# A change to a kernel

A Trainium2 kernel in raw Bass. Each change is traced through the code before it is run; then its result is given, and at the end why.

## The inputs

From the reference program:

~~~python
kernel_name = 'mk_early_fusion_d1_tok_img1024_r4_eeb9f0'
~~~

The reference program's inputs, by name, type and shape:

~~~text
x: float32 [64, 3, 224, 224]
txt: float32 [64, 77, 256]
L0_tok_ln1_g: float32 [768]
L0_tok_ln1_b: float32 [768]
L0_tok_W: float32 [768, 256]
L0_tok_b: float32 [256]
L0_tok_ln2_g: float32 [256]
L0_tok_ln2_b: float32 [256]
L0_attn_Wq: float32 [256, 256]
L0_attn_bq: float32 [256]
L0_attn_Wk: float32 [256, 256]
L0_attn_bk: float32 [256]
L0_attn_Wv: float32 [256, 256]
L0_attn_bv: float32 [256]
L0_attn_Wo: float32 [256, 256]
L0_attn_bo: float32 [256]
L0_ffn_W_r: float32 [256, 256]
L0_ffn_W_k: float32 [256, 256]
L0_ffn_W_v: float32 [256, 256]
L0_ffn_mu_r: float32 [256]
L0_ffn_mu_k: float32 [256]
~~~

## The kernel

This version passes the check below. Parts that the changes do not touch are left out, as marked.

~~~python
from contextlib import ExitStack
import concourse.bass as bass
from concourse import mybir
F32 = mybir.dt.float32
F32R = mybir.dt.float32r
ALU = mybir.AluOpType
ACT = mybir.ActivationFunctionType
AX = mybir.AxisListType
IMAGES, CH, SIDE = 64, 3, 224
PS = 16
GRID = SIDE // PS
PATCHES = GRID * GRID
HALF = PS // 2
XROWS = 2 * CH * GRID
KCH = 2 * CH
PDIM = KCH * 128
TXT = 77
T = PATCHES + TXT
TP = T + 1
E = 256
HEADS, HD = 16, 16
TT = 91
TILES = T // TT
LASTP = PATCHES - 2 * TT
GT = 8
GROUPS = 36
TG = GT * GROUPS
ROWS = GROUPS // 4
PARTS = [(0, 12), (12, 24), (24, 36)]
OUTS = 4 + 3
AVW = GT * (HD + 1)
QKV = 3 * HD
NQ = HEADS * QKV // 2
EPS = 1e-5
SLOT = 82
AT = dict(
    load=349, xcols=[365, 409, 424], stats=[367, 368, 369, 370, 398, 412, 420], sums=439, x=[408, 423, 428],
    xh=[410, 428, 438], xl=[425, 434, 442], tok=[443, 445], yt=[448, 450], stat=444, statc=444, rstd1=452,
    txt=461, y=[452, 453, 454], yn=[453, 455, 456], st2=[454, 457, 458], mv2=460, rstd2=462, hg=[462, 463, 468],
    h=[466, 470, 471], st3=[469, 472, 473], mv3=475, rstd3=478, xn=[482, 483, 485], xt=[486, 487], xnh=[488, 489],
    xnl=[489, 490], hb=535, qkv=[492, 497, 499, 502, 503, 504], qb=[497, 498, 500, 505, 508, 509], qkv_out=[502,
    506, 514], qkv_in=[515, 519, 520], spread=[531, 533, 534, 540, 548, 550, 551, 552], s=[564, 567, 570],
    mx=[567, 574, 581], sub=[570, 577, 583], exp=[572, 583, 586], pt=[580, 588, 591], ptc=[587, 594, 600],
    av=[595, 599, 600], rec=[599, 601, 605], osb=[600, 604, 607], o_out=610, o_in=614, ont=[621, 622], onh=[623,
    625], onl=[628, 629], wo=[631, 639, 640], h2=[638, 643, 646], st4=[645, 647, 648], mv4=650, rstd4=655, z=[657,
    658, 662], zt=[664, 665], ztc=[666, 667], d=[669, 673], mix=[670, 676, 677, 679], mixh=[675, 677, 678, 690],
    mixl=[682, 683, 684, 694], k=[685, 686], kr=[691, 692], ksq=[697, 703], kah=[702, 709], kal=[705, 715],
    r=[702, 706, 724], rt=[706, 713, 725], val=[716, 723, 726], rv=[724, 739, 742], add=[736, 739, 777], out=[746,
    750, 790])
BANK = dict(
    x=[3, 0, 1], tok=[1, 3], stat=[4], y=[7, 4, 7], xt=[6, 2], qkv=[7, 1, 2, 7, 2, 5], s=[3, 4, 0], pt=[6, 7, 4],
    av=[3, 6, 7], ont=[2, 1], wo=[5, 4, 2], zt=[4, 1], k=[5, 2], r=[4, 4, 7], val=[0, 1, 5])
XCUT = [(0, 5), (5, 10), (10, 14)]
def images(slot, slot_parity, step, offset):
    if (step - offset) % SLOT == 0:
        back = (step - offset) // SLOT
        n = slot + back
        if not isinstance(slot, int) or 0 <= n < IMAGES:
            yield n, (slot_parity + back) % 2
class Signal:
    def __init__(self, ctx, nc, name, per, primed=False, unit=1):
        self.sem = ctx.enter_context(nc.semaphore(name))
        self.per, self.unit = per * unit, unit
        self.base = 2 * self.per if primed else 0
    def wait(self, eng, n, count):
        eng.wait_ge(self.sem, n * self.per + (self.base + count * self.unit))
    def done(self, ins):
        ins.then_inc(self.sem, self.unit)
        return ins
def fusion_kernel(nc, x, txt, ln1_g, ln1_b, tok_w, tok_b, ln2_g, ln2_b, wq, bq, wk, bk, wv, bv, wo, bo,
                  w_r, w_k, w_v, mu_r, mu_k, out):
    with ExitStack() as ctx:
        def sb(name, shape, dt=F32):
            return ctx.enter_context(nc.sbuf_tensor(name, shape, dt))
        def sig(name, per, primed=False, unit=1):
            return Signal(ctx, nc, name, per, primed, unit)
        ident = sb("ident", [128, 128])
        ones = sb("ones", [128, 128])
        rowmask = sb("rowmask", [XROWS, GRID])
        tokmask = sb("tokmask", [128, GT])
        g2b, b2b, c0b, bob = (sb(n, [128, E]) for n in ("g2b", "b2b", "c0b", "bob"))
        bqkv = sb("bqkv", [128, HEADS, QKV])
        mus = sb("mus", [128, 2, 2])
        small = sb("small", [128, 16])
        epst, minus, powt = (small[:, k:k + TILES] for k in (0, 4, 8))
        wtok = sb("wtok", [128, 2, KCH, E], F32R)
        wqkv = sb("wqkv", [128, 2, 2, HEADS * QKV], F32R)
        wmat = {n: sb(n, [128, 2, 2, E], F32R) for n in ("woT", "wrT", "wkfT", "wvfT")}
        xim = sb("xim", [XROWS, HALF * SIDE])
        xcols = sb("xcols", [XROWS, GRID * 128])
        xst = sb("xst", [XROWS, GRID, 6])
        xs = sb("xs", [XROWS, 2, GRID])
        xtmp = sb("xtmp", [XROWS, 2, GRID])
        xspread = sb("xspread", [XROWS, 2, GRID, GRID])
        xT = sb("xT", [128, 2, KCH * GRID, GRID], F32R)
        stat1 = sb("stat1", [TT, TILES, 2])
        var1 = sb("var1", [TT, 2, TILES])
        rstd1 = sb("rstd1", [TT, TILES])
        yT = sb("yT", [128, 2, PATCHES])
        bn2, bn3, bn4 = (sb(n, [TT, TILES, 6]) for n in ("bn2", "bn3", "bn4"))
        mv2, mv3, mv4 = (sb(n, [TT, TILES, 2]) for n in ("mv2", "mv3", "mv4"))
        ve2, ve3, ve4 = (sb(n, [TT, TILES]) for n in ("ve2", "ve3", "ve4"))
        rs2, rs3, rs4 = (sb(n, [TT, TILES]) for n in ("rs2", "rs3", "rs4"))
        nm3, nm4 = (sb(n, [TT, TILES]) for n in ("nm3", "nm4"))
        yxn = sb("yxn", [TT, TILES, E])
        h = sb("h", [TT, TILES, E])
        hb = sb("hb", [TT, 2, TILES, E])
        xnT = sb("xnT", [128, 2, 2, TP], F32R)
# ... lines 109 to 124 left out
        kr = sb("kr", [128, 2, TP])
        kaf = sb("kaf", [128, 2, TP])
        kaT = sb("kaT", [128, 2, 2, TP], F32R)
        r = sb("r", [TT, TILES, E])
        rv = sb("rv", [TT, TILES, E])
        def bank(name):
            return ctx.enter_context(nc.psum_tensor(name, [128, 512], F32))
        banks = [bank(f"bank{i}") for i in range(8)]
        qkv_dram = nc.dram_tensor("qkv_dram", (TG, HEADS, QKV), F32, kind="Internal").ap()
        o_dram = nc.dram_tensor("o_dram", (HEADS, T, HD), F32, kind="Internal").ap()
        raw_in = ctx.enter_context(nc.semaphore("raw_in"))
        prep_pe = ctx.enter_context(nc.semaphore("prep_pe"))
        prep_dve = ctx.enter_context(nc.semaphore("prep_dve"))
        prep_pool = ctx.enter_context(nc.semaphore("prep_pool"))
        ready = ctx.enter_context(nc.semaphore("ready"))
        settled = ctx.enter_context(nc.semaphore("settled"))
        def settle(eng):
            eng.sem_inc(settled, 1)
        x_in = sig("x_in", 2, unit=16)
        txt_in = sig("txt_in", 1, unit=16)
        x_stats = sig("x_stats", 1, True)
        sums_pool = sig("sums_pool", 8, True)
        x_cols = sig("x_cols", 3, True)
        x_tr = sig("x_tr", 3, True)
        x_hi = sig("x_hi", 3)
        x_lo = sig("x_lo", 3)
        stat_pe = sig("stat_pe", 1, True)
        stat_sb = sig("stat_sb", 2)
        rstd1_pool = sig("rstd1_pool", 5, True)
        tok_pe = sig("tok_pe", 2, True)
        yT_sb = sig("yT_sb", 2)
        y_pe = sig("y_pe", 3, True)
        y_sb = sig("y_sb", 3, True)
        st2 = sig("st2", 3)
        mv2_sb = sig("mv2_sb", 3)
        rs2_pool = sig("rs2_pool", 2, True)
        hg = sig("hg", 3)
        h_sb = sig("h_sb", 3, True)
        st3 = sig("st3", 3)
        mv3_sb = sig("mv3_sb", 3)
        rs3_pool = sig("rs3_pool", 4)
# ... lines 166 to 170 left out
        qkv_sb = sig("qkv_sb", 6, True)
        qkv_out = [sig(f"qkv_out{c}", 1, True, unit=16) for c in range(TILES)]
        qkv_in = sig("qkv_in", 3, True, unit=16)
        hb_sb = sig("hb_sb", 1, True)
        kvb_sb = sig("kvb_sb", 8, True)
# ... lines 176 to 183 left out
        o_sb = sig("o_sb", 3, True)
        o_out = sig("o_out", OUTS, True, unit=16)
        on_in = sig("on_in", 1, True, unit=16)
        on_pe = sig("on_pe", 2, True)
        on_hi = sig("on_hi", 2)
# ... lines 189 to 213 left out
        READ = dict(x=x_lo, tok=yT_sb, stat=stat_sb, y=y_sb, xt=xn_lo, qkv=qkv_sb, s=s_sub, pt=pt_sb, av=o_sb,
                    ont=on_lo, wo=h2_sb, zt=zT_sb, k=kr_sb, r=r_tanh, val=rv_sb)
        def step_of(kind, j):
            return AT[kind][j] if isinstance(AT[kind], list) else AT[kind]
        JOBS = sorted(((kind, j) for kind in BANK for j in range(len(BANK[kind]))), key=lambda job: step_of(*job) % SLOT)
        def place(kind, j):
            return banks[BANK[kind][j]]
        block = ctx.enter_context(nc.Block())
        offsets = [o for at in AT.values() for o in (at if isinstance(at, list) else [at])]
        FIRST = max(offsets) // SLOT + 1
        LAST = IMAGES + min(offsets) // SLOT
        LAST -= (LAST - FIRST) % 2
        END = IMAGES + max(offsets) // SLOT
        def slots(eng, body):
            for slot in range(min(offsets) // SLOT, FIRST):
                body(slot, slot % 2)
            with eng.Fori(0, (LAST - FIRST) // 2) as i:
                for u in range(2):
                    body(i * 2 + (FIRST + u), (FIRST + u) % 2)
            for slot in range(LAST, END):
                body(slot, slot % 2)
# ... lines 235 to 239 left out
        WEIGHTS = [wq, wk, wv, wo, w_r, w_k, w_v]
        rawsq = flat[:, 3584:3584 + 7 * 2 * E].rearrange("p (n a e) -> p n a e", n=7, a=2)
        DVE_TOK = KCH + 1 + KCH + 1 + KCH + 2
        RAWS = 4 + 2 + 7 + 2 + 7 + 1
        @block.sync
        def _(sp):
            with nc.allow_non_contiguous_dma(reason="small vectors, once"):
                for c in range(2):
                    sp.dma_start(lnt[:, 3 * c:3 * c + 3], ln1_g[384 * c:384 * c + 384].rearrange("(p c) -> p c", c=CH)).then_inc(raw_in, 16)
                    sp.dma_start(lnt[:, 6 + 3 * c:9 + 3 * c], ln1_b[384 * c:384 * c + 384].rearrange("(p c) -> p c", c=CH)).then_inc(raw_in, 16)
                for s, v in ((0, mu_k), (1, mu_r)):
                    sp.dma_start(mus[:, s, :], v.rearrange("(k p) -> p k", p=128)).then_inc(raw_in, 16)
                for dst, v in ((g2b[:, :], ln2_g), (b2b[:, :], ln2_b), (c0b[:, :], tok_b), (bob[:, :], bo),
                               (bnat[:, 0, :], bq), (bnat[:, 1, :], bk), (bnat[:, 2, :], bv)):
                    sp.dma_start(dst, v.rearrange("(a e) -> a e", a=1).broadcast_to((128, E))).then_inc(raw_in, 16)
            for half in range(2):
                sp.dma_start(raw[:, 3 * half:3 * half + 3, :],
                             tok_w[384 * half:384 * half + 384, :].rearrange("(p c) e -> p c e", c=CH)).then_inc(raw_in, 16)
            for n, w in enumerate(WEIGHTS):
                sp.dma_start(rawsq[:, n, :, :], w.rearrange("(a p) e -> p a e", p=128)).then_inc(raw_in, 16)
            sp.wait_ge(prep_pool, 1)
            sp.dma_start(qkv_dram[T:TG, :, :].rearrange("t i j -> t (i j)"), qkvt[0:TG - T, 0, :]).then_inc(raw_in, 16)
            def after(signal, n, count):
                signal.wait(sp, n, count)
                settle(sp)
            def body(slot, par):
                for s in range(SLOT):
                    for n, p in images(slot, par, s, AT["load"]):
                        after(x_cols, n - 1, 3)
                        after(x_stats, n - 1, 1)
                        for half in range(2):
                            src = x[bass.ds(n, 1), :, :, :].rearrange("b c (i r) w -> (b c i) (r w)", r=PS)
                            x_in.done(sp.dma_start(xim[half * 42:half * 42 + 42, :],
                                                   src[:, half * HALF * SIDE:(half + 1) * HALF * SIDE]))
                    for n, p in images(slot, par, s, AT["txt"]):
                        after(hb_sb, n - 1, 1)
                        after(xn_sb, n - 1, 3)
                        txt_in.done(sp.dma_start(h[LASTP:TT, 2, :], txt[bass.ds(n, 1), :, :].rearrange("b t e -> (b t) e")))
                    for c in range(TILES):
                        for n, p in images(slot, par, s, AT["qkv_out"][c]):
                            after(qkv_sb, n, 2 * c + 2)
                            if c == 0:
                                after(qkv_in, n - 1, 3)
                            qkv_out[c].done(sp.dma_start(qkv_dram[TT * c:TT * c + TT, :, :].rearrange("t i j -> t (i j)"), qkvt[:, c, :]))
                    for c in range(TILES):
                        for n, p in images(slot, par, s, AT["qkv_in"][c]):
                            g0, g1 = TT * c // GT, TT * (c + 1) // GT if c < 2 else GROUPS
                            after(qkv_out[c], n, 1)
                            if c == 0:
                                after(kvb_sb, n - 1, 8)
                                after(s_pe, n - 1, 3)
                            qkv_in.done(sp.dma_start(qkv[:, g0:g1, :], qkv_dram[GT * g0:GT * g1, :, :].rearrange("(g t) i j -> (t i) g j", t=GT)))
                    for n, p in images(slot, par, s, AT["o_out"]):
                        after(o_sb, n, 3)
                        after(on_in, n - 1, 1)
                        full = T // (4 * GT)
                        dst = o_dram[:, 0:4 * GT * full, :].rearrange("q (b j t) d -> q j b (t d)", b=full, j=4)
                        for j in range(4):
                            o_out.done(sp.dma_start(dst[:, j, :, :], osb[32 * j:32 * j + HEADS, 0:full, :]))
                        for j in range(OUTS - 4):
                            t0 = GT * (4 * full + j)
                            t1 = min(t0 + GT, T)
                            o_out.done(sp.dma_start(o_dram[:, t0:t1, :].rearrange("q t d -> q (t d)"),
                                                    osb[32 * j:32 * j + HEADS, full, 0:HD * (t1 - t0)]))
                    for n, p in images(slot, par, s, AT["o_in"]):
                        after(o_out, n, OUTS)
                        after(on_pe, n - 1, 2)
                        rows = o_dram.rearrange("q t d -> (q t d)").rearrange("(c p e) -> p c e", c=TILES, e=E)
                        on_in.done(sp.dma_start(on[:, :, :], rows))
                    for c in range(TILES):
                        for n, p in images(slot, par, s, AT["out"][c]):
                            after(out_sb, n, c + 1)
                            if c == 0:
                                after(out_dma, n - 1, 3)
                            o = out[bass.ds(n, 1), :, :].rearrange("b t e -> (b t) e")
                            out_dma.done(sp.dma_start(o[TT * c:TT * c + TT, :], h2[:, p, c, :]))
            slots(sp, body)
            out_dma.wait(sp, IMAGES - 1, 3)
            qkv_in.wait(sp, IMAGES - 1, 3)
            on_in.wait(sp, IMAGES - 1, 1)
        @block.gpsimd
        def _(pool):
            def prep(ins):
                ins.then_inc(prep_pool, 1)
# ... lines 324 to 352 left out
            def rsqrt(n, mv, ve, rs, done, nm=None):
                done.done(nc.gpsimd.tensor_tensor(ve[:, :], mv[:, :, 1], epst[0:TT, :], ALU.add))
                done.wait(pool, n, 1)
                done.done(nc.gpsimd.tensor_tensor(rs[:, :], ve[:, :], powt[0:TT, :], ALU.pow))
                if nm is not None:
                    done.done(nc.gpsimd.tensor_tensor(nm[:, :], mv[:, :, 0], minus[0:TT, :], ALU.mult))
                    done.wait(pool, n, 3)
                    done.done(nc.gpsimd.tensor_tensor(nm[:, :], nm[:, :], rs[:, :], ALU.mult))
            def body(slot, par):
                for s in range(SLOT):
                    for n, p in images(slot, par, s, AT["sums"]):
                        me, mo, ve, vo = (xst[:, :, k] for k in (1, 4, 2, 5))
                        x_stats.wait(pool, n, 1)
                        stat_pe.wait(pool, n - 1, 1)
                        sums_pool.done(nc.gpsimd.tensor_tensor(xs[:, 0, :], me, mo, ALU.add))
# ... lines 368 to 440 left out
        def _(dve):
            V = nc.vector
            count = [0]
            def prep(ins):
                ins.then_inc(prep_dve, 1)
                count[0] += 1
                return count[0]
# ... lines 448 to 466 left out
            for n in range(len(WEIGHTS)):
                scale = {0: HD ** -0.5, 6: 0.5}.get(n, 1.0)
                dve.wait_ge(prep_pe, 3 + n)
                for k in range(2):
                    src = banks[n % 2][:, E * k:E * k + E]
                    if n < 3:
                        src = src.rearrange("p (h d) -> p d h", d=HD) if n < 2 else src.rearrange("p (h d) -> p h d", d=HD)
                        hi, lo = (wqkv[:, a, k, :].rearrange("p (i c) -> p i c", c=QKV)[:, :, HD * n:HD * n + HD] for a in range(2))
                    else:
                        hi, lo = (wmat[("woT", "wrT", "wkfT", "wvfT")[n - 3]][:, a, k, :] for a in range(2))
                    c = prep(V.tensor_scalar(hi, src, scale, None, ALU.mult))
                    dve.wait_ge(prep_dve, c)
                    c = prep(V.scalar_tensor_tensor(out=lo, in0=src, scalar=scale, in1=hi.bitcast(F32),
                                                    op0=ALU.mult, op1=ALU.subtract))
            for n in range(3):
                src = bnat[:, n, :].rearrange("p (h d) -> p d h", d=HD) if n < 2 else bnat[:, n, :].rearrange("p (h d) -> p h d", d=HD)
                c = prep(V.tensor_scalar(bqkv[:, :, HD * n:HD * n + HD], src, HD ** -0.5 if n == 0 else 1.0, None, ALU.mult))
            dve.wait_ge(prep_dve, c)
            dve.wait_ge(prep_pool, 22)
            c = prep(V.tensor_copy(kvb[:, :, :, 2 * HD], tokmask[:, :].unsqueeze(1).broadcast_to((128, GROUPS, GT))))
            dve.wait_ge(prep_dve, c)
            dve.sem_inc(ready, 1)
            def aggregate(n, c, bn, st, mv, mv_sb, rows=TT):
                st.wait(dve, n, c + 1)
                settle(dve)
                mv_sb.done(V.bn_aggr(mv[0:rows, c, :], bn[0:rows, c, :]))
            def body(slot, par):
                for s in range(SLOT):
# ... lines 495 to 502 left out
                            mx_sb.wait(dve, n, part + 1)
                            pt_pe.wait(dve, n - 1, part + 1)
                            s_sub.done(V.tensor_tensor(probs[:, r0:r1, :, :].rearrange("p b t k -> p (b t) k"), sc,
                                                       mx[:, GT * r0:GT * r1].unsqueeze(2).broadcast_to((128, GT * (r1 - r0), HD)), ALU.subtract))
                        val = place("av", part)[:, 0:GT * (r1 - r0) * (HD + 1)].rearrange("p (t d) -> p t d", d=HD + 1)
                        for n, p in images(slot, par, s, AT["rec"][part]):
                            av_pe.wait(dve, n, part + 1)
                            rsum_sb.done(V.reciprocal(rsum[:, GT * r0:GT * r1].unsqueeze(2), val[:, :, HD:HD + 1]))
                        for n, p in images(slot, par, s, AT["osb"][part]):
                            av_pe.wait(dve, n, part + 1)
                            rsum_sb.wait(dve, n, part + 1)
                            o_out.wait(dve, n - 1, OUTS)
                            o_sb.done(V.tensor_tensor(osb[:, r0:r1, :].rearrange("p b (t d) -> p (b t) d", d=HD),
                                                      val[:, :, 0:HD],
                                                      rsum[:, GT * r0:GT * r1].unsqueeze(2).broadcast_to((128, GT * (r1 - r0), HD)), ALU.mult))
                    for k in range(7):
                        for n, p in images(slot, par, s, AT["stats"][k]):
                            if k == 0:
                                x_in.wait(dve, n, 2)
                                sums_pool.wait(dve, n - 1, 4)
                            for w in (2 * k, 2 * k + 1):
                                last = V.bn_stats(xst[:, w, :], xim[:, :].rearrange("p (r w) -> p r w", w=SIDE)[:, :, PS * w:PS * w + PS])
                            if k == 6:
                                x_stats.done(last)
                    for job, (w0, w1) in enumerate(XCUT):
                        for n, p in images(slot, par, s, AT["xl"][job]):
                            x_hi.wait(dve, n, job + 1)
                            src = place("x", job)[:, 0:XROWS * (w1 - w0)].rearrange("p (w j) -> p j w", j=XROWS)
                            x_lo.done(V.tensor_tensor(xT[:, 1, :, w0:w1], src, xT[:, 0, :, w0:w1].bitcast(F32), ALU.subtract))
                    for n, p in images(slot, par, s, AT["statc"]):
                        stat_pe.wait(dve, n, 1)
                        rstd1_pool.wait(dve, n - 1, 5)
                        src = place("stat", 0)
                        stat_sb.done(V.tensor_copy(stat1[:, 0:2, :], src[0:TT, 0:4].rearrange("p (c s) -> p c s", s=2)))
                        stat_sb.done(V.tensor_copy(stat1[0:LASTP, 2, :], src[0:LASTP, 4:6]))
                    for c in range(TILES):
                        rows = TT if c < 2 else LASTP
                        for n, p in images(slot, par, s, AT["yn"][c]):
                            y_pe.wait(dve, n, c + 1)
                            rstd1_pool.wait(dve, n, 5)
                            xn_pe.wait(dve, n - 1, 2)
                            y_sb.done(V.scalar_tensor_tensor(out=yxn[0:rows, c, :], in0=place("y", c)[0:rows, 0:E],
                                                             scalar=rstd1[0:rows, c:c + 1], in1=c0b[0:rows, :], op0=ALU.mult, op1=ALU.add))
                        for n, p in images(slot, par, s, AT["st2"][c]):
                            y_sb.wait(dve, n, c + 1)
                            st2.done(V.bn_stats(bn2[0:rows, c, :], yxn[0:rows, c, :]))
                        for n, p in images(slot, par, s, AT["mv2"]):
                            rs2_pool.wait(dve, n - 1, 2)
                            aggregate(n, c, bn2, st2, mv2, mv2_sb, rows)
                    for c in range(TILES):
                        rows = TT if c < 2 else LASTP
                        for n, p in images(slot, par, s, AT["hg"][c]):
                            mv2_sb.wait(dve, n, c + 1)
                            hg.done(V.scalar_tensor_tensor(out=yxn[0:rows, c, :], in0=yxn[0:rows, c, :], scalar=mv2[0:rows, c, 0:1],
                                                           in1=g2b[0:rows, :], op0=ALU.subtract, op1=ALU.mult))
                        for n, p in images(slot, par, s, AT["h"][c]):
                            rs2_pool.wait(dve, n, 2)
                            hb_sb.wait(dve, n - 1, 1)
                            xn_sb.wait(dve, n - 1, 3)
                            hg.wait(dve, n, c + 1)
                            h_sb.done(V.scalar_tensor_tensor(out=h[0:rows, c, :], in0=yxn[0:rows, c, :], scalar=rs2[0:rows, c:c + 1],
                                                             in1=b2b[0:rows, :], op0=ALU.mult, op1=ALU.add))
                    for c in range(TILES):
                        for n, p in images(slot, par, s, AT["st3"][c]):
                            h_sb.wait(dve, n, c + 1)
                            if c == 2:
                                txt_in.wait(dve, n, 1)
                            st3.done(V.bn_stats(bn3[:, c, :], h[:, c, :]))
                        for n, p in images(slot, par, s, AT["mv3"]):
                            aggregate(n, c, bn3, st3, mv3, mv3_sb)
# ... lines 573 to 576 left out
                    for job in range(6):
                        for n, p in images(slot, par, s, AT["qb"][job]):
                            c, half = job // 2, job % 2
                            qkv_pe.wait(dve, n, job + 1)
                            if half == 0:
                                qkv_out[c].wait(dve, n - 1, 1)
# ... lines 583 to 588 left out
                    for c in range(TILES):
# ... lines 590 to 595 left out
                        for n, p in images(slot, par, s, AT["st4"][c]):
                            h2_sb.wait(dve, n, c + 1)
                            st4.done(V.bn_stats(bn4[:, c, :], h2[:, p, c, :]))
                        for n, p in images(slot, par, s, AT["mv4"]):
                            rs4_pool.wait(dve, n - 1, 4)
# ... lines 601 to 617 left out
        def _(act):
            A = nc.scalar
            act.wait_ge(ready, 1)
            def body(slot, par):
                for s in range(SLOT):
                    for t in range(GT):
                        for n, p in images(slot, par, s, AT["spread"][t]):
                            if t == 0:
                                qkv_in.wait(act, n, 3)
                                av_pe.wait(act, n - 1, 3)
                            kvb_sb.done(A.activation(kvb[:, :, t, 0:2 * HD], qkv[:, :, HD:QKV], ACT.Copy, scale=tokmask[:, t:t + 1]))
                    for part, (g0, g1) in enumerate(PARTS):
                        r0, r1 = g0 // 4, g1 // 4
                        for n, p in images(slot, par, s, AT["exp"][part]):
                            s_sub.wait(act, n, part + 1)
                            p_exp.done(A.activation(probs[:, r0:r1, :, :], probs[:, r0:r1, :, :], ACT.Exp))
                        for n, p in images(slot, par, s, AT["ptc"][part]):
                            pt_pe.wait(act, n, part + 1)
                            av_pe.wait(act, n - 1, part + 1)
                            pt_sb.done(A.activation(probsT[:, r0:r1, :], place("pt", part)[:, 0:128 * (r1 - r0)], ACT.Copy))
                    for job, (w0, w1) in enumerate(XCUT):
                        for n, p in images(slot, par, s, AT["xcols"][job]):
                            if job == 0:
                                x_in.wait(act, n, 2)
                                x_tr.wait(act, n - 1, 3)
                            x_cols.done(A.activation(
                                xcols[:, 128 * w0:128 * w1].rearrange("p (w r q) -> p w r q", r=HALF, q=PS),
                                xim[:, :].rearrange("p (r w q) -> p w r q", r=HALF, q=PS)[:, w0:w1, :, :], ACT.Copy))
                        for n, p in images(slot, par, s, AT["xh"][job]):
                            x_tr.wait(act, n, job + 1)
                            if job == 0:
                                tok_pe.wait(act, n - 1, 2)
                            src = place("x", job)[:, 0:XROWS * (w1 - w0)].rearrange("p (w j) -> p j w", j=XROWS)
                            x_hi.done(A.activation(xT[:, 0, :, w0:w1], src, ACT.Copy))
                    for m in range(2):
                        for n, p in images(slot, par, s, AT["yt"][m]):
                            tok_pe.wait(act, n, m + 1)
                            y_pe.wait(act, n - 1, 3)
                            yT_sb.done(A.activation(yT[:, m, :], place("tok", m)[:, 0:PATCHES], ACT.Copy))
                    for c in range(TILES):
                        for n, p in images(slot, par, s, AT["xn"][c]):
                            rs3_pool.wait(act, n, 4)
                            st2.wait(act, n, 3)
                            h_sb.wait(act, n, 3)
                            txt_in.wait(act, n, 1)
                            xn_pe.wait(act, n - 1, 2)
                            xn_sb.done(A.activation(yxn[:, c, :], h[:, c, :], ACT.Identity, bias=nm3[:, c:c + 1], scale=rs3[:, c:c + 1]))
                    for k in range(2):
                        for n, p in images(slot, par, s, AT["xnh"][k]):
                            xn_pe.wait(act, n, k + 1)
                            qkv_pe.wait(act, n - 1, 6)
                            xn_hi.done(A.activation(xnT[:, 0, k, 0:T], place("xt", k)[:, 0:T], ACT.Copy))
                    for k in range(2):
                        for n, p in images(slot, par, s, AT["onh"][k]):
                            on_pe.wait(act, n, k + 1)
                            wo_pe.wait(act, n - 1, 3)
                            on_hi.done(A.activation(onT[:, 0, k, 0:T], place("ont", k)[:, 0:T], ACT.Copy))
                    for c in range(TILES):
                        for n, p in images(slot, par, s, AT["z"][c]):
# ... lines 677 to 679 left out
                    for k in range(2):
                        for n, p in images(slot, par, s, AT["ztc"][k]):
                            z_pe.wait(act, n, k + 1)
                            mix_sb.wait(act, n - 1, 4)
                            zT_sb.done(A.activation(zT[:, k, 1:TP], place("zt", k)[:, 0:T], ACT.Copy))
                    for j in range(4):
                        for n, p in images(slot, par, s, AT["mixh"][j]):
                            w, k = j // 2, j % 2
                            mix_sb.wait(act, n, j + 1)
                            (r_pe if w else k_pe).wait(act, n - 1, 3 if w else 2)
                            mix_hi.done(A.activation(mixp[:, w, 0, k, :], mixf[:, j, :], ACT.Copy))
                    for m in range(2):
                        for n, p in images(slot, par, s, AT["kr"][m]):
# ... lines 693 to 706 left out
        def _(pe):
            mm, tr = nc.tensor.matmul, nc.tensor.transpose
            def product(psum, left, right):
                terms = [(a, b, k) for k in range(2) for a, b in ((0, 0), (0, 1), (1, 0))]
                for t, (a, b, k) in enumerate(terms):
                    last = mm(psum, left(a, k), right(b, k), start=t == 0, stop=t == len(terms) - 1)
                return last
            def turn(slot, kind, j):
                same = [job for job in JOBS if BANK[job[0]][job[1]] == BANK[kind][j]]
                at = same.index((kind, j)) - 1
                while True:
                    if at < 0:
                        at, slot = at + len(same), slot - 1
                    kind, j = same[at]
                    n = slot - step_of(kind, j) // SLOT
                    if not isinstance(slot, int) or 0 <= n < IMAGES:
                        return READ[kind].wait(pe, n, 2 if kind == "stat" else j + 1)
                    if slot < 0:
                        return
                    at -= 1
            pe.wait_ge(raw_in, RAWS * 16)
            pe.wait_ge(prep_pool, 6)
            pe.wait_ge(prep_dve, KCH)
            for ch in range(KCH):
                last = mm(banks[0][:, 0:E], c0rep[:, ch, :], raw[:, ch, :], start=ch == 0, stop=ch == KCH - 1)
            last.then_inc(prep_pe, 1)
            pe.wait_ge(prep_dve, 2 * KCH + 1)
            for ch in range(KCH):
                last = mm(banks[2][:, 0:E], ones[:, :], raw[:, ch, :], start=ch == 0, stop=ch == KCH - 1)
            last.then_inc(prep_pe, 1)
            for n in range(len(WEIGHTS)):
                if n >= 2:
                    pe.wait_ge(prep_dve, DVE_TOK + 4 * (n - 1))
                for k in range(2):
                    for a in range(2):
                        last = tr(banks[n % 2][:, E * k + 128 * a:E * k + 128 * a + 128], rawsq[:, n, a, 128 * k:128 * k + 128], ident[:, :])
                last.then_inc(prep_pe, 1)
            pe.wait_ge(ready, 1)
            def body(slot, par):
                for s in range(SLOT):
                    for part, (g0, g1) in enumerate(PARTS):
                        for n, p in images(slot, par, s, AT["s"][part]):
                            if part == 0:
                                kvb_sb.wait(pe, n, 8)
                            turn(slot, "s", part)
                            for g in range(g0, g1):
                                row, j = (g - g0) // 4, g % 4
                                last = mm(place("s", part)[32 * j:32 * j + 32, 128 * row:128 * row + 128], qkv[:, g, 0:2 * HD],
                                          kvb[:, g, :, 0:HD], start=True, stop=True)
                            s_pe.done(last)
                        for n, p in images(slot, par, s, AT["pt"][part]):
                            p_exp.wait(pe, n, part + 1)
                            turn(slot, "pt", part)
                            for row in range((g1 - g0) // 4):
                                last = tr(place("pt", part)[:, 128 * row:128 * row + 128],
                                          probs[:, g0 // 4 + row, :, :].rearrange("p t k -> p (t k)"), ident[:, :])
                            pt_pe.done(last)
                        for n, p in images(slot, par, s, AT["av"][part]):
                            pt_sb.wait(pe, n, part + 1)
                            turn(slot, "av", part)
                            for g in range(g0, g1):
                                row, j = (g - g0) // 4, g % 4
                                last = mm(place("av", part)[32 * j:32 * j + 32, AVW * row:AVW * row + AVW], probsT[:, g // 4, 32 * j:32 * j + 32],
                                          kvb[:, g, :, HD:2 * HD + 1], start=True, stop=True)
                            av_pe.done(last)
                    for job, (w0, w1) in enumerate(XCUT):
                        for n, p in images(slot, par, s, AT["x"][job]):
                            x_cols.wait(pe, n, job + 1)
                            turn(slot, "x", job)
                            for w in range(w0, w1):
                                last = tr(place("x", job)[:, XROWS * (w - w0):XROWS * (w - w0) + XROWS],
                                          xcols[:, 128 * w:128 * w + 128], ident[0:XROWS, 0:XROWS])
                            x_tr.done(last)
                    for m in range(2):
                        for n, p in images(slot, par, s, AT["tok"][m]):
                            x_lo.wait(pe, n, 3)
                            turn(slot, "tok", m)
                            terms = [(a, b, ch) for ch in range(KCH) for a, b in ((0, 0), (0, 1), (1, 0))]
                            for t, (a, b, ch) in enumerate(terms):
                                last = mm(place("tok", m)[:, 0:PATCHES], wtok[:, a, ch, 128 * m:128 * m + 128],
                                          xT[:, b, GRID * ch:GRID * ch + GRID, :], start=t == 0, stop=t == len(terms) - 1)
                            tok_pe.done(last)
                    for n, p in images(slot, par, s, AT["stat"]):
                        turn(slot, "stat", 0)
                        sums_pool.wait(pe, n, 8)
                        for c in range(TILES):
                            rows = TT if c < 2 else LASTP
                            for v in range(2):
                                last = mm(place("stat", 0)[0:rows, 2 * c + v:2 * c + v + 1],
                                          xspread[:, v, :, :].rearrange("p i w -> p (i w)")[:, TT * c:TT * c + rows],
                                          ones[0:XROWS, 0:1], start=True, stop=True)
                        stat_pe.done(last)
                    for c in range(TILES):
                        rows = TT if c < 2 else LASTP
                        for n, p in images(slot, par, s, AT["y"][c]):
                            yT_sb.wait(pe, n, 2)
                            turn(slot, "y", c)
                            for m in range(2):
                                last = tr(place("y", c)[0:rows, 128 * m:128 * m + 128], yT[:, m, TT * c:TT * c + rows], ident[:, :])
                            y_pe.done(last)
                    for k in range(2):
                        for n, p in images(slot, par, s, AT["xt"][k]):
                            xn_sb.wait(pe, n, 3)
                            turn(slot, "xt", k)
                            for c in range(TILES):
                                last = tr(place("xt", k)[:, TT * c:TT * c + TT], yxn[:, c, 128 * k:128 * k + 128], ident[0:TT, 0:TT])
                            xn_pe.done(last)
                    for job in range(6):
                        for n, p in images(slot, par, s, AT["qkv"][job]):
                            c, half = job // 2, job % 2
                            xn_lo.wait(pe, n, 2)
                            turn(slot, "qkv", job)
                            qkv_pe.done(product(place("qkv", job)[0:TT, 0:NQ], lambda a, k: xnT[:, a, k, TT * c:TT * c + TT],
                                                lambda b, k: wqkv[:, b, k, NQ * half:NQ * half + NQ]))
                    for k in range(2):
                        for n, p in images(slot, par, s, AT["ont"][k]):
                            on_in.wait(pe, n, 1)
                            turn(slot, "ont", k)
                            for c in range(TILES):
                                last = tr(place("ont", k)[:, TT * c:TT * c + TT], on[:, c, 128 * k:128 * k + 128], ident[0:TT, 0:TT])
                            on_pe.done(last)
                    for c in range(TILES):
                        for n, p in images(slot, par, s, AT["wo"][c]):
                            on_lo.wait(pe, n, 2)
                            turn(slot, "wo", c)
                            wo_pe.done(product(place("wo", c)[0:TT, 0:E], lambda a, k: onT[:, a, k, TT * c:TT * c + TT],
                                               lambda b, k: wmat["woT"][:, b, k, :]))
                    for k in range(2):
                        for n, p in images(slot, par, s, AT["zt"][k]):
                            z_sb.wait(pe, n, 3)
                            turn(slot, "zt", k)
                            for c in range(TILES):
                                last = tr(place("zt", k)[:, TT * c:TT * c + TT], z[:, c, 128 * k:128 * k + 128], ident[0:TT, 0:TT])
                            z_pe.done(last)
                    for m in range(2):
                        for n, p in images(slot, par, s, AT["k"][m]):
                            mix_lo.wait(pe, n, 2)
                            turn(slot, "k", m)
                            k_pe.done(product(place("k", m)[:, 0:TP], lambda a, k: wmat["wkfT"][:, a, k, 128 * m:128 * m + 128],
                                              lambda b, k: mixp[:, 0, b, k, :]))
                    for c in range(TILES):
                        for n, p in images(slot, par, s, AT["r"][c]):
                            mix_lo.wait(pe, n, 4)
                            turn(slot, "r", c)
                            r_pe.done(product(place("r", c)[0:TT, 0:E], lambda a, k: mixp[:, 1, a, k, TT * c:TT * c + TT],
                                              lambda b, k: wmat["wrT"][:, b, k, :]))
                        for n, p in images(slot, par, s, AT["val"][c]):
                            ka_lo.wait(pe, n, 2)
                            turn(slot, "val", c)
                            val_pe.done(product(place("val", c)[0:TT, 0:E], lambda a, k: kaT[:, a, k, TT * c:TT * c + TT],
                                                lambda b, k: wmat["wvfT"][:, b, k, :]))
            slots(pe, body)
INPUTS = ["x", "txt", "L0_tok_ln1_g", "L0_tok_ln1_b", "L0_tok_W", "L0_tok_b", "L0_tok_ln2_g", "L0_tok_ln2_b",
          "L0_attn_Wq", "L0_attn_bq", "L0_attn_Wk", "L0_attn_bk", "L0_attn_Wv", "L0_attn_bv", "L0_attn_Wo",
          "L0_attn_bo", "L0_ffn_W_r", "L0_ffn_W_k", "L0_ffn_W_v", "L0_ffn_mu_r", "L0_ffn_mu_k"]
def kernel(**inputs):
# ... lines 863 to 867 left out
    for name in INPUTS:
        a = np.ascontiguousarray(inputs[name])
        arrays[f"in_{name}"] = a
        args.append(nc.dram_tensor(f"in_{name}", a.shape, mybir.dt.from_np(a.dtype), kind="ExternalInput").ap())
    args.append(nc.dram_tensor("out", (IMAGES, T, E), F32, kind="ExternalOutput").ap())
# ... lines 873 to 875 left out
~~~

## The check

Each version is built for the chip and then run in the instruction-level simulator with its race detector on. The run must end, and the outputs must be finite and agree with the reference within bounds. A version can fail by a data race, a semaphore race, a deadlock, NaN or inf, wrong values, a read of memory that it has not written, or a refusal by the build. The simulator fills memory that was never written with NaN and refuses most reads of bytes that still belong to an earlier tile. The race detector takes semaphore waits and drains, with what follows from them, as order. Queue order serves between TensorE's matmuls and transposes, except in the row-tile case below; on another engine it does not order a compute instruction's write after an earlier compute instruction's read, whatever the distance. It also counts as data races, when nothing orders them, two engines on one PSUM bank and 32-partition quadrant, reads included; two matmuls from different row tiles of one tiling mode into one bank and quadrant; and two Pool instructions in which different Q7 cores both read or both write the same 16 partitions, the cores being counted from each operand's start partition. A wait on an engine's compute instruction covers its earlier compute instructions. Most reads of SBUF or PSUM bytes last written under another tensor's name are refused, padding included.

## Change 1, to the kernel above

~~~diff
--- before.py
+++ after.py
@@ -34,7 +34,7 @@
 EPS = 1e-5
 SLOT = 82
 AT = dict(
-    load=349, xcols=[365, 409, 424], stats=[367, 368, 369, 370, 398, 412, 420], sums=439, x=[408, 423, 428],
+    load=349, stats=[367, 368, 369, 370, 398, 412, 420], sums=439, x=[408, 423, 428],
     xh=[410, 428, 438], xl=[425, 434, 442], tok=[443, 445], yt=[448, 450], stat=444, statc=444, rstd1=452,
     txt=461, y=[452, 453, 454], yn=[453, 455, 456], st2=[454, 457, 458], mv2=460, rstd2=462, hg=[462, 463, 468],
     h=[466, 470, 471], st3=[469, 472, 473], mv3=475, rstd3=478, xn=[482, 483, 485], xt=[486, 487], xnh=[488, 489],
@@ -86,8 +86,7 @@
         wtok = sb("wtok", [128, 2, KCH, E], F32R)
         wqkv = sb("wqkv", [128, 2, 2, HEADS * QKV], F32R)
         wmat = {n: sb(n, [128, 2, 2, E], F32R) for n in ("woT", "wrT", "wkfT", "wvfT")}
-        xim = sb("xim", [XROWS, HALF * SIDE])
-        xcols = sb("xcols", [XROWS, GRID * 128])
+        xim = sb("xim", [XROWS, 2, HALF * SIDE])
         xst = sb("xst", [XROWS, GRID, 6])
         xs = sb("xs", [XROWS, 2, GRID])
         xtmp = sb("xtmp", [XROWS, 2, GRID])
@@ -144,7 +143,6 @@
         txt_in = sig("txt_in", 1, unit=16)
         x_stats = sig("x_stats", 1, True)
         sums_pool = sig("sums_pool", 8, True)
-        x_cols = sig("x_cols", 3, True)
         x_tr = sig("x_tr", 3, True)
         x_hi = sig("x_hi", 3)
         x_lo = sig("x_lo", 3)
@@ -265,11 +263,11 @@
             def body(slot, par):
                 for s in range(SLOT):
                     for n, p in images(slot, par, s, AT["load"]):
-                        after(x_cols, n - 1, 3)
-                        after(x_stats, n - 1, 1)
+                        after(x_tr, n - 2, 3)
+                        after(x_stats, n - 2, 1)
                         for half in range(2):
                             src = x[bass.ds(n, 1), :, :, :].rearrange("b c (i r) w -> (b c i) (r w)", r=PS)
-                            x_in.done(sp.dma_start(xim[half * 42:half * 42 + 42, :],
+                            x_in.done(sp.dma_start(xim[half * 42:half * 42 + 42, p, :],
                                                    src[:, half * HALF * SIDE:(half + 1) * HALF * SIDE]))
                     for n, p in images(slot, par, s, AT["txt"]):
                         after(hb_sb, n - 1, 1)
@@ -521,7 +519,7 @@
                                 x_in.wait(dve, n, 2)
                                 sums_pool.wait(dve, n - 1, 4)
                             for w in (2 * k, 2 * k + 1):
-                                last = V.bn_stats(xst[:, w, :], xim[:, :].rearrange("p (r w) -> p r w", w=SIDE)[:, :, PS * w:PS * w + PS])
+                                last = V.bn_stats(xst[:, w, :], xim[:, p, :].rearrange("p (r w) -> p r w", w=SIDE)[:, :, PS * w:PS * w + PS])
                             if k == 6:
                                 x_stats.done(last)
                     for job, (w0, w1) in enumerate(XCUT):
@@ -636,13 +634,6 @@
                             av_pe.wait(act, n - 1, part + 1)
                             pt_sb.done(A.activation(probsT[:, r0:r1, :], place("pt", part)[:, 0:128 * (r1 - r0)], ACT.Copy))
                     for job, (w0, w1) in enumerate(XCUT):
-                        for n, p in images(slot, par, s, AT["xcols"][job]):
-                            if job == 0:
-                                x_in.wait(act, n, 2)
-                                x_tr.wait(act, n - 1, 3)
-                            x_cols.done(A.activation(
-                                xcols[:, 128 * w0:128 * w1].rearrange("p (w r q) -> p w r q", r=HALF, q=PS),
-                                xim[:, :].rearrange("p (r w q) -> p w r q", r=HALF, q=PS)[:, w0:w1, :, :], ACT.Copy))
                         for n, p in images(slot, par, s, AT["xh"][job]):
                             x_tr.wait(act, n, job + 1)
                             if job == 0:
@@ -771,11 +762,12 @@
                             av_pe.done(last)
                     for job, (w0, w1) in enumerate(XCUT):
                         for n, p in images(slot, par, s, AT["x"][job]):
-                            x_cols.wait(pe, n, job + 1)
+                            x_in.wait(pe, n, 2)
                             turn(slot, "x", job)
+                            rows = xim[:, p, :].rearrange("p (r w) -> p r w", w=SIDE)
                             for w in range(w0, w1):
                                 last = tr(place("x", job)[:, XROWS * (w - w0):XROWS * (w - w0) + XROWS],
-                                          xcols[:, 128 * w:128 * w + 128], ident[0:XROWS, 0:XROWS])
+                                          rows[:, :, PS * w:PS * w + PS], ident[0:XROWS, 0:XROWS])
                             x_tr.done(last)
                     for m in range(2):
                         for n, p in images(slot, par, s, AT["tok"][m]):
~~~

### Trace

1. Hunks in order.
 - `AT`: the key `xcols=[365, 409, 424]` goes.
 - Buffers: `xim` becomes [84, 2, 1792]; `xcols` [84, 1792] goes.
 - Signals: `x_cols` goes; `x_in` stays `sig("x_in", 2, unit=16)`.
 - Load: the waits become `after(x_tr, n - 2, 3)` and `after(x_stats, n - 2, 1)`; the destination becomes `xim[..., p, :]`.
 - DVE `stats`: reads `xim[:, p, :]`.
 - ACT: the `xcols` copies go, with their waits on `x_in` and `x_tr`.
 - PE `x`: waits `x_in.wait(pe, n, 2)` and transposes a strided view of `xim` into the `x` banks 3, 0, 1.

2. Space. `xim` had 1792 × 4 = 7168 bytes per partition and `xcols` 14 × 128 × 4 = 7168. The new `xim` has 2 × 7168 = 14336. The total is unchanged.

3. Parity. Does `p` name the same half for writer and readers? `images` yields `n = slot + back` with parity `(slot_parity + back) % 2`, which is n % 2. In the `Fori`, `i * 2 + (FIRST + u)` has parity `(FIRST + u) % 2`. Image 0 uses half 0, image 1 half 1, image 63 half 1. Load, stats and transposes all take `p` this way, so writer and readers agree.

4. New PE operand. `rows[:, :, PS * w:PS * w + PS]` is [84, 8, 16], steps 224 and 1 elements, 128 columns in the order (r, q). The removed copy produced `(w r q)`, so for a fixed w the order is the same and `xT` is unchanged. Partitions come from dim 0 with one row's step, the start is element-aligned, and the operand is in SBUF, which TensorE reads. The output is 128 × 84 fp32; five of them take 420 columns of a 512-column bank. The existing `xT[:, b, GRID * ch:GRID * ch + GRID, :]` is likewise an operand with two free dims, though as the moving one. Whether the builder's `transpose` asks for a flat input is not printed; the Trainium skill does not say.

5. Removed waits. The ACT block waited on `x_in` (n) and `x_tr` (n - 1). The second guarded `xcols`, which is gone. `xh` keeps `x_tr.wait(act, n, job + 1)` and `tok_pe.wait(act, n - 1, 2)`. PE now waits on `x_in` itself. The DVE wait on `x_in` at `stats[0]` and the `sums_pool` wait for `xst` remain.

6. Overwriting a half. Load n writes the half last used by image n - 2. Its readers are the transposes, closed by `x_tr` (n - 2, 3), and the `bn_stats`, closed by `x_stats` (n - 2, 1), which sits on the last of them and covers the earlier ones. For n = 0, `x_tr` is asked for -6 + 6 + 3 = 3 and `x_stats` for -2 + 2 + 1 = 1; for n = 1, 6 and 2. A primed signal starts at twice its `per`, 6 and 2, so both loads pass at once; the priming lines are partly left out. Load 2 asks for 9 and 3, which image 0 produces. This protects the bytes and cannot stall: load n needs only image n - 2.

7. Completion counting on `x_in`. Can two loads be in flight on this one semaphore? Load n adds 2 × 16. The readers of image n wait for 32n + 32: 32 for image 0, 64 for image 1. Before the change, load n + 1 waited for `x_cols` (n, 3), whose ACT producer had waited for `x_in` (n), so image n had landed before any increment of image n + 1 could be issued. The new waits name n - 2 only, so another chain must provide this.

8. Middle trip. Load n is at 349 = 4 × 82 + 21: slot n + 4, position 21. Load n + 1 is at slot n + 5, position 21. Between them SP runs, among others, `qkv_out[0]` at 502 = 6 × 82 + 10, slot n + 5, position 10, image n - 1, with `after(qkv_sb, n, 2)`. The `qb` jobs run in the DVE block at 497 and 498, positions 5 and 6 of slot n + 5 (the line that increments `qkv_sb` is left out). DVE's `stats[0]` for image n is at 367 = 4 × 82 + 39, slot n + 4, earlier in DVE's program, and begins with `x_in.wait(dve, n, 2)`. So that wait on SP implies image n has landed before load n + 1. With n = 1: `qkv_out[0]` of image 0, slot 6 position 10, precedes load 2 at slot 6 position 21 and implies image 1 has landed. The steady state is covered, through an unrelated signal.

9. First trip, n = 0. `min(offsets) // SLOT` is 349 // 82 = 4. In slot 4 SP issues load 0 at position 21. Positions 22 to 81 of slot 4 and 0 to 20 of slot 5 name only images below 0: `qkv_out[0]` in slot 5 would be image 5 - 6 = -1, `out[0]` image 5 - 9 = -4, `txt` in slot 4 image -1. `images` yields none. So load 1 follows in slot 5 with only the two primed waits of step 6, both already met. Nothing between them depends on load 0 landing.

10. Consequence. Four DMAs of 16 are in flight on `x_in`, two for half 0 and two for half 1. DVE at `stats[0]` of image 0 waits for 32, as does PE at `x[0]`. The value 32 can be reached with load 1's increments, or any mixture, while load 0's bytes are missing. Does queue order on SP save it? The Trainium skill's DMA page states that completion is not FIFO per issuing engine, and that two DMAs in flight sharing one semaphore can fill each other's count; it asks for one semaphore per in-flight slot. No such split exists here, though `qkv_out` is split per `c`. The suspicion stands: the waits for 32 can be met by different increments.

11. Last trip. Load 63 in slot 67 follows `qkv_out[0]` of image 61 at position 10, so step 8 covers it. The final SP waits on `out_dma`, `qkv_in` and `on_in` are untouched. The gap is only at the first pair.

12. Weighing. The unordered increments of loads 0 and 1 on `x_in` are there on every schedule, and the first wait on 32 meets them. The unordered read of `xim[:, 0, :]` is the same fault seen as a data race, reached through that wait. The builder's view of a three-dimensional transpose input is a smaller doubt. The forecast is a semaphore race on `x_in`.

Verdict before the run: it fails with a semaphore race (chance of passing: 9 in 100).

### Result

The version was refused by the build.

~~~text
AssertionError: matmul: the stationary operand (lhsT) lowers to [[3584, 84], [224, 8], [1, 16]], which must be a [K, M] pattern with exactly one free dimension (got 3 dims including the partition dim); slice or rearrange lhsT so its free dims merge (the compiler back end: "RHS AP can only have one free dimension")
  line 697, in fusion_kernel: @block.tensor
  line 850, in _: slots(pe, body)
  line 227, in slots: body(slot, slot % 2)
  line 769, in body: last = tr(place("x", job)[:, XROWS * (w - w0):XROWS * (w - w0) + XROWS],
~~~

## Trying a fix

Step 4 left this open. The message rejects the transpose input, which becomes the stationary operand: [3584, 84] is the partitions of `xim` (2 × 1792 elements apart), [224, 8] the image rows, [1, 16] the pixels of one patch. 224 is not 16 × 1, so the two free dims cannot merge. The removed `xcols` copy had made each patch column 128 adjacent elements; the line reading `rows[:, :, PS * w:PS * w + PS]` lost that. The repair has to supply (w r q) order without the ACT copy, so the load must write it: one DMA per image row keeps three dims, as other printed DMAs have. `x_in` then counts 16 DMAs, and `bn_stats` reads the same 128 elements. Step 10's mixing of loads 0 and 1 on `x_in` needs load n to wait for load n - 1.

~~~diff
--- before.py
+++ after.py
@@ -140,5 +140,5 @@
         def settle(eng):
             eng.sem_inc(settled, 1)
-        x_in = sig("x_in", 2, unit=16)
+        x_in = sig("x_in", PS, unit=16)
         txt_in = sig("txt_in", 1, unit=16)
         x_stats = sig("x_stats", 1, True)
@@ -266,8 +266,12 @@
                         after(x_tr, n - 2, 3)
                         after(x_stats, n - 2, 1)
+                        after(x_in, n - 1, PS)
                         for half in range(2):
                             src = x[bass.ds(n, 1), :, :, :].rearrange("b c (i r) w -> (b c i) (r w)", r=PS)
-                            x_in.done(sp.dma_start(xim[half * 42:half * 42 + 42, p, :],
-                                                   src[:, half * HALF * SIDE:(half + 1) * HALF * SIDE]))
+                            dst = xim[half * 42:half * 42 + 42, p, :].rearrange("p (w r q) -> p w r q", r=HALF, q=PS)
+                            for row in range(HALF):
+                                at = (half * HALF + row) * SIDE
+                                x_in.done(sp.dma_start(dst[:, :, row, :],
+                                                       src[:, at:at + SIDE].rearrange("p (w q) -> p w q", q=PS)))
                     for n, p in images(slot, par, s, AT["txt"]):
                         after(hb_sb, n - 1, 1)
@@ -517,8 +521,8 @@
                         for n, p in images(slot, par, s, AT["stats"][k]):
                             if k == 0:
-                                x_in.wait(dve, n, 2)
+                                x_in.wait(dve, n, PS)
                                 sums_pool.wait(dve, n - 1, 4)
                             for w in (2 * k, 2 * k + 1):
-                                last = V.bn_stats(xst[:, w, :], xim[:, p, :].rearrange("p (r w) -> p r w", w=SIDE)[:, :, PS * w:PS * w + PS])
+                                last = V.bn_stats(xst[:, w, :], xim[:, p, 128 * w:128 * w + 128])
                             if k == 6:
                                 x_stats.done(last)
@@ -763,10 +767,9 @@
                     for job, (w0, w1) in enumerate(XCUT):
                         for n, p in images(slot, par, s, AT["x"][job]):
-                            x_in.wait(pe, n, 2)
+                            x_in.wait(pe, n, PS)
                             turn(slot, "x", job)
-                            rows = xim[:, p, :].rearrange("p (r w) -> p r w", w=SIDE)
                             for w in range(w0, w1):
                                 last = tr(place("x", job)[:, XROWS * (w - w0):XROWS * (w - w0) + XROWS],
-                                          rows[:, :, PS * w:PS * w + PS], ident[0:XROWS, 0:XROWS])
+                                          xim[:, p, 128 * w:128 * w + 128], ident[0:XROWS, 0:XROWS])
                             x_tr.done(last)
                     for m in range(2):
~~~

Each transpose now takes 84 partitions by 128 adjacent elements, one free dim, in the old (r, q) order. The new wait orders every increment of load n after the whole of load n - 1; for image 0 it asks for 0. Space is unchanged. The risks are the count, which reaches 64 × 256 = 16384, the 64-byte runs of 16 interleaved DMAs, and left-out lines that might use `xim` or `x_in`. A pass is likelier than not. Chance of passing: 76 in 100.

The patched version passed the check.

The run confirms that the refusal is gone and that the flat 128-element reads, the new load order and the count of 16 pass; it was not run on a chip. The patch cures the fault. The `x_in` wait was not tested alone, so its need is unproven by a run. It gives up having loads 0 and 1 in flight together; by steps 8 and 11, which rest on the left-out line that increments `qkv_sb`, every later pair was already ordered. One semaphore per half of `xim` was another place to mend. Nor was the load the only place that could supply the (w r q) order: a copy on another engine could too. In the message, `[1, 16]` is the 16 pixels of one row of a patch, not a whole patch.

## Why change 1 failed

The build's message gives the rule: the stationary operand must have exactly one free dimension, and a transpose's data input is that operand. Before the change the ACT copy into `xcols` supplied it. In the patched version the load itself writes the (w r q) order, so the copy stays away. The assertion is raised while the program is being built, so no semaphore counted.

On a chip. The build refuses this version, so no program exists and nothing reaches a chip.

The trace in hindsight. Step 4 had the right operand, "[84, 8, 16], steps 224 and 1 elements", but left open whether `transpose` accepts it. It compared with `xT[:, b, GRID * ch:GRID * ch + GRID, :]`, which is a moving operand and whose free dims merge: 14 rows of 14 at step 14 are one run of 196. Printed calls flatten a first input: `probs` with `"p t k -> p (t k)"`, `xspread` with `"p i w -> p (i w)"`. That habit, and the removed copy, were the hint. Step 12 then ranked this operand as "a smaller doubt" below the semaphore race, and its forecast was false: the build refuses the operand before any wait is simulated.

Steps 7 to 10 name loads 0 and 1 sharing `x_in`. No run reached that fault: the first version was not built, and the patched version does not have it. The Trainium skill's page "DMA: Bandwidth & Descriptors" supports the suspicion. In the patched version `after(x_in, n - 1, PS)` orders load n's increments after those that the wait for load n - 1 counts.

To carry over. When a change gives a matmul or transpose a new view as its stationary operand, as when it drops a staging copy, write out the [step, count] pairs of the stationary operand and check that its free dims merge into one.
